# A change to a kernel

A Trainium2 kernel in raw Bass. Each change is traced through the code before it is run; then its result is given, and at the end why.

## The inputs

From the reference program:

~~~python
kernel_name = 'mk_xattn_seq_d4_seqx_r8_7bd52a'
~~~

The reference program's inputs, by name, type and shape:

~~~text
x: float32 [32, 56, 256]
ctx_2048: float32 [32, 1500, 256]
mask_Bx1xSxS2_ff0: float32 [32, 1, 56, 1500]
mask_BxS2_ik0: int32 [32, 1500]
L0_xattn_Wq: float32 [256, 256]
L0_xattn_bq: float32 [256]
L0_xattn_Wk: float32 [256, 64]
L0_xattn_bk: float32 [64]
L0_xattn_Wv: float32 [256, 64]
L0_xattn_bv: float32 [64]
L0_xattn_Wo: float32 [256, 256]
L0_xattn_bo: float32 [256]
L0_xattn_gamma: float32 [256]
L0_xattn_beta: float32 [256]
L1_xattn_ln1_w: float32 [256]
L1_xattn_ln1_b: float32 [256]
L1_xattn_ln2_w: float32 [256]
L1_xattn_ln2_b: float32 [256]
L1_xattn_maa_x: float32 [256]
L1_xattn_maa_w1: float32 [256, 160]
L1_xattn_maa_w2: float32 [5, 32, 256]
L1_xattn_maa_stack: float32 [5, 256]
L1_xattn_time_decay: float32 [256]
L1_xattn_decay_w1: float32 [256, 64]
L1_xattn_decay_w2: float32 [64, 256]
L1_xattn_faaaa: float32 [32, 8]
L1_xattn_Wr: float32 [256, 256]
L1_xattn_Wk: float32 [256, 256]
L1_xattn_Wv: float32 [256, 256]
L1_xattn_Wg: float32 [256, 256]
L1_xattn_Wo: float32 [256, 256]
L1_xattn_gn_w: float32 [256]
L1_xattn_gn_b: float32 [256]
L1_xattn_ffn_maa_k: float32 [256]
L1_xattn_ffn_maa_r: float32 [256]
L1_xattn_ffn_Wk: float32 [256, 256]
L1_xattn_ffn_Wr: float32 [256, 256]
L1_xattn_ffn_Wv: float32 [256, 256]
L2_xattn_q_w: float32 [256, 256]
L2_xattn_q_b: float32 [256]
L2_xattn_kv_w: float32 [256, 512]
L2_xattn_kv_b: float32 [512]
L2_xattn_out_w: float32 [256, 256]
L2_xattn_out_b: float32 [256]
L2_xattn_postnorm_w: float32 [256]
L2_xattn_mlp_w1: float32 [256, 1024]
L2_xattn_mlp_b1: float32 [1024]
L2_xattn_mlp_w2: float32 [1024, 256]
L2_xattn_mlp_b2: float32 [256]
L3_xattn_ln1_w: float32 [256]
L3_xattn_ln1_b: float32 [256]
L3_xattn_ln2_w: float32 [256]
L3_xattn_ln2_b: float32 [256]
L3_xattn_maa_x: float32 [256]
L3_xattn_maa_w1: float32 [256, 160]
L3_xattn_maa_w2: float32 [5, 32, 256]
L3_xattn_maa_stack: float32 [1, 5, 256]
L3_xattn_time_decay: float32 [256]
L3_xattn_td_w1: float32 [256, 64]
L3_xattn_td_w2: float32 [64, 256]
L3_xattn_u: float32 [32, 8, 1]
L3_xattn_Wr: float32 [256, 256]
L3_xattn_Wk: float32 [256, 256]
L3_xattn_Wv: float32 [256, 256]
L3_xattn_Wg: float32 [256, 256]
L3_xattn_Wo: float32 [256, 256]
L3_xattn_gn_w: float32 [256]
L3_xattn_gn_b: float32 [256]
L3_xattn_ffn_maa_k: float32 [256]
L3_xattn_ffn_maa_r: float32 [256]
L3_xattn_Wfk: float32 [256, 256]
L3_xattn_Wfr: float32 [256, 256]
L3_xattn_Wfv: float32 [256, 256]
~~~

## The kernel

This version passes the check below. Parts that the changes do not touch are left out, as marked.

~~~python
import numpy as np
from contextlib import ExitStack
import concourse.bass as bass
from concourse import mybir
from concourse.alu_op_type import AluOpType as ALU
F32 = mybir.dt.float32
BF16 = mybir.dt.bfloat16
I32 = mybir.dt.int32
ACT = mybir.ActivationFunctionType
AX_X = mybir.AxisListType.X
P = 128
B, L, E = 32, 56, 256
S = 1500
KC = E // P
T = B * L
PAIRS = B // 2
HALF = 64
NEG_BIG = -3.0e38
# ... lines 19 to 68 left out
def wait_apart(eng, passed, which, value):
    eng.wait_ge(which, value)
# ... lines 71 to 79 left out
def layer0(nc, x_nat, a, passed):
# ... lines 81 to 83 left out
    with ExitStack() as ctx:
# ... lines 85 to 122 left out
        ps = ctx.enter_context(nc.psum_tensor("ps_a", [P, 8, 512], F32))
# ... lines 124 to 152 left out
        def load_q(sp, b, to, which):
            for h in range(2):
                sp.dma_start(to[h * SROWS // 2:(h + 1) * SROWS // 2, :, h],
                             q_view[h, bass.ds(b, 1)].rearrange("o p j n -> p (o j) n")).then_inc(which, 16)
# ... lines 157 to 169 left out
        def two_banks(bank, rows=P):
# ... lines 171 to 177 left out
        def split_k(pool, n, kk):
# ... lines 179 to 181 left out
            pool.tensor_copy(k_piece[:, 0], kk).then_inc(hi_done, 1)
            wait_apart(pool, passed, hi_done, n + 1)
            pool.tensor_tensor(k_rest[:], kk, k_piece[:, 0], ALU.subtract).then_inc(rest_done, 1)
# ... lines 185 to 212 left out
        def early_sp(sp):
# ... lines 214 to 220 left out
            for dst, src in ((ident, a["ident"]), (bo, a["bo"]), (x_nat, a["x_nat"]),
# ... lines 222 to 255 left out
        def early_dve(dve):
# ... lines 257 to 263 left out
            for c in range(CHUNKS):
                for g in range(G):
# ... lines 266 to 269 left out
                    dve.tensor_scalar(q32[c % 2][:, :, g * L:(g + 1) * L],
                                      ps[0:KVH * HD, Q_BANKS[g], 0:CW].rearrange("p (b l) -> p b l", l=L),
                                      bq[:, g:g + 1], float(HD) ** -0.5, ALU.add, ALU.mult).then_inc(q_add, 1)
# ... lines 273 to 278 left out
            dve.tensor_tensor(x_nat[:], x_nat[:], bo[:].unsqueeze(1).to_broadcast([P, PAIRS, E]),
                              ALU.add).then_inc(x_bias, 1)
# ... lines 281 to 294 left out
        def used(kind, n, i):
            return {"row": (row_read, ROWS * n + i + 1), "kv": (kv_read, NKV * n + i + 1), "turn": (vt_read, n + 1),
                    "den": (inv_done, n + 1), "out": (x_done, n + 1), "neg": (flag_done, n + 1)}[kind]
        def room(pe, b, at):
            at -= 2
            while not isinstance(b, int) or b >= -2:
# ... lines 301 to 304 left out
                if there(kind, b + off):
                    wait_apart(pe, passed, *used(kind, b + off, i))
# ... lines 307 to 338 left out
        def pe_body(pe, b, par):
# ... lines 340 to 364 left out
            def values(n, t, which):
                _, rows = tokens(t)
                if t == 0:
                    pe.wait_ge(vt_read, n + 1)
                    if not known or n > 0:
                        pe.wait_ge(acc_read, n)
                pe.wait_ge(probs_done, UNITS * n + NJ * (t + 1))
                for h in range(2):
                    for j in range(NJ):
                        lhs = vp[which][0:rows, t].rearrange("p k c -> p (k c)")[:, 64 * j + 16 * h:64 * j + 16 * h + 32]
                        mm = pe.matmul(ps[32 * j:32 * j + 32, ACC, 0:QW], lhs, probs[t % 2][0:rows, j, h],
                                       start=(t == 0 and h == 0), stop=(t == NT - 1), skip_group_check=True)
                mm.then_inc(pv_mm, 1)
            def rows(n, u, which, bank):
# ... lines 379 to 384 left out
                for i in range(2):
                    at = slice(c * SU + i * SC, c * SU + (i + 1) * SC)
                    mm = pe.matmul(ps[0:2 * L, bank + i, 0:SC], q_row[which][:, j, h, gp * 2 * L:(gp + 1) * 2 * L],
                                   ks[which][0:SROWS, j, at], start=True, stop=True)
# ... lines 389 to 428 left out
            for t in range(NT):
# ... lines 430 to 432 left out
                if t == 0 and prev:
                    values(b - 1, NT - 1, nx)
                if t > 0 and cur:
                    values(b, t - 1, par)
# ... lines 437 to 479 left out
        def dve_body(dve, b, par):
            known = isinstance(b, int)
            nx = 1 - par
            def reduce_rows(n, u, which, bank):
# ... lines 484 to 487 left out
                dve.tensor_tensor_reduce(
                    out=masked[:, u % 2], in0=two_banks(bank, 2 * L), in1=in_two(mask[which][:, c * SU:(c + 1) * SU]),
                    scale=1.0, scalar=NEG_BIG, op0=ALU.add, op1=ALU.max,
                    accum_out=part_max[:, r, c:c + 1]).then_inc(row_read, 1)
            def pieces(n):
# ... lines 493 to 498 left out
                dve.scalar_tensor_tensor(neg_piece[:, 0], row_max[:], -1.0, ones[0:2 * L].to_broadcast([2 * L, NR]),
                                         ALU.mult, ALU.mult).then_inc(chain, 1)
                dve.wait_ge(chain, k + 2)
                dve.scalar_tensor_tensor(neg_rest[:], row_max[:], -1.0, neg_piece[:, 0], ALU.mult,
# ... lines 503 to 507 left out
            for at, (t, pos, kind, off, i) in enumerate(FRONT_UNITS):
# ... lines 509 to 530 left out
                elif kind == "out":
# ... lines 532 to 534 left out
                    rows = x_nat[first:first + L, bass.ds(tile, 1), :].rearrange("p o e -> p (o e)")
                    dve.tensor_tensor(rows, ps[first:first + L, bank, 0:E], rows, ALU.add).then_inc(x_done, 1)
# ... lines 537 to 543 left out
        def pool_body(pool, b, par):
            known = isinstance(b, int)
            nx = 1 - par
            if there("row", b - 1):
# ... lines 548 to 550 left out
                pool.tensor_tensor(o_n[:], o_raw[:], den_inv[:], ALU.mult).then_inc(norm_done, 1)
# ... lines 552 to 589 left out
CB = 8
CP = CB // 2
N = CB * L
H, HS = 32, 8
MIX = (1, 0, 2, 3, 4)
VEC = ("ln1_w", "ln1_b", "ln2_w", "ln2_b", "maa_x", "m0", "m1", "m2", "m3", "m4", "td", "gn_w", "gn_b", "u",
       "fmk", "fmr")
LN_EPS = 1e-5
# ... lines 598 to 603 stand in the diff
CHUNKS_R = B // CB
def product_order(xt_at):
    out = []
    for c in range(-1, CHUNKS_R):
        n = c + 1
        now, ahead = c >= 0, n < CHUNKS_R
# ... lines 610 to 615 stand in the diff
                    out += [("xt", k, n) for k in range(KC)]
            out.append(("bonus", 1, c))
            out += [("mean", k, c) for k in range(KC)]
# ... lines 619 to 625 stand in the diff
def rwkv(nc, x_nat, a, tag, after_layer0, passed):
    sems = []
    with ExitStack() as ctx:
        def sb(name, shape, dt=F32):
            return ctx.enter_context(nc.sbuf_tensor(f"{tag}_{name}", shape, dt))
        def sem(name):
            sems.append(ctx.enter_context(nc.semaphore(f"{tag}_{name}")))
            return sems[-1]
# ... lines 634 to 639 left out
        wr, wk, wv, wg, wo, fk, fr, fv = [sb(n, [P, KC, E]) for n in "wr wk wv wg wo fk fr fv".split()]
# ... lines 641 to 647 left out
        loads = [(w1, tag + "w1"), (w2, tag + "w2"), (dw1, tag + "dw1"),
                 (dw2, tag + "dw2"), (wr, tag + "wr"), (wk, tag + "wk"), (wv, tag + "wv"), (wg, tag + "wg"),
                 (wo, tag + "wo"), (fk, tag + "fk"), (fr, tag + "fr"), (fv, tag + "fv"), (vsel, "vsel"),
                 (osel, "osel"), (head_sum, "head_sum"), (head_mean, "head_mean"), (s0, "s0")]
        if after_layer0:
# ... lines 653 to 655 left out
        stats = [sb(f"stats{i}", [P, CP, 6]) for i in range(2)]
        mv = [sb(f"mv{i}", [P, CP, 2]) for i in range(2)]
        sd = [sb(f"sd{i}", [P, CP]) for i in range(2)]
        rstd = [sb(f"rstd{i}", [P, CP]) for i in range(2)]
        shift = [sb(f"shift{i}", [P, CP]) for i in range(2)]
        xhat, xhat2 = [sb(n, [P, CP, E]) for n in ("xhat", "xhat2")]
        xn, xn2 = [sb(n, [P, KC, N]) for n in ("xn", "xn2")]
# ... lines 663 to 686 left out
        relu = sb("relu", [P, KC, N])
        kk = sb("kk", [P, KC, N + 8])
        r_th = sb("r_th", [P, 2, 2 * E])
        rv = sb("rv", [P, 2, 2 * E])
        ps = ctx.enter_context(nc.psum_tensor(f"ps_{tag}", [P, 8, 512], F32))
        made = {n: sem(n + "_made") for n in PRODUCTS}
        used = {n: sem(n + "_used") for n in PRODUCTS}
        names = ("first_loaded loaded preset stat0 stat1 stat2 aggr0 aggr1 aggr2 sd0 sd1 sd2 r0 r1 r2 z0 z1 z2 ln0a ln0b ln0c xhat1 xhat2 "
# ... lines 695 to 701 stand in the diff
            bank[unit] = n % 6
            before[unit] = order[n - 6] if n >= 6 else None
        Y_BANKS = (6, 7)
        def v(k, name):
            i = VEC.index(name)
            return vec[:, k, i:i + 1]
        def by_batch(ap):
            return ap.rearrange("p (b l) -> p b l", l=L)
        with nc.Block() as block:
# ... lines 711 to 718 left out
            def _(pe):
# ... lines 720 to 722 left out
                def room(unit):
                    if before[unit]:
                        name, i, c = before[unit]
                        pe.wait_ge(used[name], PRODUCTS[name] * c + i + 1)
                def out(unit, rows=P, n=N):
                    return ps[0:rows, bank[unit], 0:n]
                def project(unit, c, w_sb, x_sb, m):
# ... lines 730 to 733 left out
                    mm.then_inc(made[unit[0]], 1)
                def natural_rows_of(unit, c, x_sb, w_sb):
# ... lines 736 to 744 left out
                    mm.then_inc(made[unit[0]], 1)
                def turn(unit, rows):
                    room(unit)
                    for g in range(CP):
                        mm = pe.transpose(ps[:, bank[unit], g * P:(g + 1) * P],
                                          rows[:, g, unit[1] * P:(unit[1] + 1) * P], ident[:])
                    mm.then_inc(made[unit[0]], 1)
                def products():
                    for unit in order:
                        name, i, c = unit
                        if name == "xt":
                            pe.wait_ge(s["xhat1"], CP * (c + 1))
                            turn(unit, xhat)
                        elif name == "xt2":
                            pe.wait_ge(s["xhat2"], CP * (c + 1))
                            turn(unit, xhat2)
                        elif name == "lora":
# ... lines 762 to 765 left out
                        elif name == "mix":
                            j = MIX[i // 2]
                            pe.wait_ge(used["lora"], 2 * (c + 1))
                            room(unit)
                            pe.matmul(out(unit), w2[:, j, (i % 2) * P:(i % 2 + 1) * P], th[:, j // 4, :],
                                      start=True, stop=True).then_inc(made["mix"], 1)
# ... lines 772 to 776 left out
                        elif name == "dec2":
                            pe.wait_ge(used["dec1"], c + 1)
                            room(unit)
                            pe.matmul(out(unit), dw2[:, i * P:(i + 1) * P], hw[:], start=True,
                                      stop=True).then_inc(made["dec2"], 1)
                        elif name == "vb":
                            k, j = i // HS, i % HS
                            if j == 0:
                                pe.wait_ge(used["val"], 2 * c + k + 1)
# ... lines 786 to 788 left out
                            pe.matmul(by_batch(out(unit))[:, :, 1:L], vsel[:, j], by_batch(vt[:, k])[:, :, 0:L - 1],
                                      start=True, stop=True).then_inc(made["vb"], 1)
                            if i >= SUM_LAG:
                                sum_state(c, i - SUM_LAG)
                        elif name == "bonus":
                            pe.wait_ge(s["ruk"], 2 * c + i + 1)
                            room(unit)
                            pe.matmul(out(unit), head_sum[:], ruk[:, i], start=True, stop=True)\
                              .then_inc(made["bonus"], 1)
# ... lines 798 to 800 left out
                        elif name == "mean":
                            pe.wait_ge(used["y"], 2 * c + i + 1)
                            room(unit)
                            pe.matmul(out(unit), head_mean[:], yo[:, i], start=True, stop=True)\
                              .then_inc(made["mean"], 1)
                        elif name == "var":
                            pe.wait_ge(s["sq"], 2 * c + i + 1)
                            room(unit)
                            pe.matmul(out(unit), head_mean[:], sq[:, i], start=True, stop=True)\
                              .then_inc(made["var"], 1)
# ... lines 811 to 813 left out
                        elif name == "fk":
                            pe.wait_ge(s["xk2"], 2 * (c + 1))
                            project(unit, c, fk, xk2, i)
                        elif name == "fr":
                            pe.wait_ge(s["xr2"], 2 * (c + 1))
                            natural_rows_of(unit, c, xr2, fr)
                        elif name == "fv":
                            pe.wait_ge(s["kk"], 2 * (c + 1))
                            natural_rows_of(unit, c, kk, fv)
                def sum_state(c, i):
                    k, j = divmod(i, HS)
                    if j == 0 and c > 0:
                        pe.wait_ge(used["y"], 2 * c + k - 1)
# ... lines 827 to 832 left out
            def _(act):
                act.wait_ge(s["first_loaded"], 16 * len(first_loads))
                act.wait_ge(s["preset"], 6 + KC)
                def deviation(c, n, which):
                    act.wait_ge(s[f"aggr{n}"], CP * (c + 1))
                    own = n // 2
                    act.activation(sd[own][:], mv[own][:, :, 1], ACT.Sqrt, bias=eps[:, which:which + 1])\
                       .then_inc(s[f"sd{n}"], 1)
                def read(name, c, i, out_ap, func, in_ap=None, **more):
                    act.wait_ge(made[name], PRODUCTS[name] * c + i + 1)
                    in_ap = ps[:, bank[name, i, c], 0:N] if in_ap is None else in_ap
                    return act.activation(out_ap, in_ap, func, **more)
                def turned(c, name, to, scale, bias):
                    for k in range(KC):
# ... lines 847 to 857 stand in the diff
                def decay(c):
                    read("dec1", c, 0, hw[:], ACT.Tanh).then_inc(used["dec1"], 1)
                    for k in range(KC):
                        read("dec2", c, k, dec_e[:, k], ACT.Exp, bias=v(k, "td")).then_inc(used["dec2"], 1)
                    if c > 0:
                        act.wait_ge(s["state"], 16 * c)
                    for k in range(KC):
                        act.wait_ge(used["dec2"], 2 * c + k + 1)
                        act.activation(by_batch(w[:, k])[:, :, 1:L], by_batch(dec_e[:, k])[:, :, 0:L - 1], ACT.Exp,
                                       scale=-1.0).then_inc(s["dec_w"], 1)
                    for k in range(KC):
                        read("key", c, k, kt[:, k, :, 1:L + 1], ACT.Copy,
                             by_batch(ps[:, bank["key", k, c], 0:N])).then_inc(used["key"], 1)
# ... lines 871 to 878 stand in the diff
                            act.activation(sq[:, k], dev[:, k], ACT.Square).then_inc(s["sq"], 1)
                    if more:
                        for i in range(2):
                            read("lora", n, i, th[:, i], ACT.Tanh).then_inc(used["lora"], 1)
                    if now:
                        for k in range(KC):
                            read("var", c, k, gsd[:, k], ACT.Sqrt, bias=eps[:, 0:1]).then_inc(used["var"], 1)
                    if more:
                        decay(n)
                        if c >= 0:
                            act.wait_ge(used["bonus"], 2 * (c + 1))
                        copies(n, "val", vt)
                    if now:
                        deviation(c, 2, 0)
                    if more:
                        if c >= 0:
                            act.wait_ge(s["rs"], 16 * (c + 1))
                        copies(n, "rec", rt)
                    if now:
                        turned(c, "xt2", xn2, "ln2_w", "ln2_b")
# ... lines 899 to 910 stand in the diff
                dve.wait_ge(s["preset"], 6 + KC)
                def rows_of(c):
                    return x_nat[:, c * CP:(c + 1) * CP, :]
                def spread(c, n):
                    own = n // 2
                    for g in range(CP):
                        dve.bn_stats(stats[own][:, g], rows_of(c)[:, g]).then_inc(s[f"stat{n}"], 1)
                    dve.wait_ge(s[f"stat{n}"], CP * (c + 1))
                    for g in range(CP):
                        dve.bn_aggr(mv[own][:, g], stats[own][:, g]).then_inc(s[f"aggr{n}"], 1)
                def normalize(c, n, to, done):
# ... lines 922 to 925 left out
                    dve.scalar_tensor_tensor(shift[own][:], mv[own][:, :, 0], -1.0, rstd[own][:], ALU.mult, ALU.mult)\
                       .then_inc(s[f"z{n}"], 1)
                    dve.wait_ge(s[f"z{n}"], c + 1)
                    for g in range(CP):
                        dve.tensor_scalar(to[:, g], rows_of(c)[:, g], rstd[own][:, g:g + 1], shift[own][:, g:g + 1],
                                          ALU.mult, ALU.add).then_inc(s[done], 1)
                def scaled(c):
                    dve.wait_ge(s["ln0a"], CP * (c + 1))
                    dve.tensor_tensor(xhat[:], xhat[:], ln0_g[:].unsqueeze(1).to_broadcast([P, CP, E]), ALU.mult)\
                       .then_inc(s["ln0b"], 1)
                def shifted(c):
                    dve.wait_ge(s["ln0b"], c + 1)
                    dve.tensor_tensor(rows_of(c), xhat[:], ln0_b[:].unsqueeze(1).to_broadcast([P, CP, E]), ALU.add)\
                       .then_inc(s["ln0c"], 1)
                    dve.wait_ge(s["ln0c"], c + 1)
                def token_shift(c, row, xa, xb):
                    name, xn_of, sx_of = ("xt", xn, sx) if row == 1 else ("xt2", xn2, sx2)
                    dve.wait_ge(used[name], 2 * (c + 1))
# ... lines 944 to 946 left out
                       .then_inc(s[xa], 1)
                    dve.tensor_tensor(s4[:, :, :, 0], st[:, row][:, :, c * CB:(c + 1) * CB], x4[:, :, :, 0],
                                      ALU.subtract).then_inc(s[xb], 1)
                    dve.wait_ge(s[xa], c + 1)
                    dve.wait_ge(s[xb], c + 1)
                def toward_lora(c):
                    for k in range(KC):
                        dve.scalar_tensor_tensor(xx[:, k], sx[:, k], v(k, "maa_x"), xn[:, k], ALU.mult, ALU.add)\
# ... lines 955 to 961 stand in the diff
                    elif what == "norm0":
                        normalize(c, 0, xhat, "ln0a")
                    elif what == "gain0":
                        scaled(c)
                    elif what == "bias0":
                        shifted(c)
                    elif what == "stat1":
                        spread(c, 1)
                    elif what == "norm1":
                        normalize(c, 1, xhat, "xhat1")
                    elif what == "shift":
                        token_shift(c, 1, "sxa", "sxb")
                    elif what == "lora":
                        toward_lora(c)
                def part_of(c, n):
                    j = MIX[n]
                    for k in range(KC):
                        dve.wait_ge(made["mix"], 10 * c + 2 * n + k + 1)
                        if n >= 2:
                            dve.wait_ge(s["mixed"], 5 * c + n - 1)
                        dve.scalar_tensor_tensor(part[:, n % 2, k], ps[:, bank["mix", 2 * n + k, c], 0:N],
                                                 v(k, f"m{j}"), sx[:, k], ALU.add, ALU.mult).then_inc(used["mix"], 1)
                def head_output(c, k):
                    dve.wait_ge(made["bonus"], 2 * c + k + 1)
                    dve.tensor_tensor(cv[:, k], ps[:, bank["bonus", k, c], 0:N], vt[:, k], ALU.mult)\
                       .then_inc(used["bonus"], 1)
# ... lines 988 to 993 stand in the diff
                        if i < KC * HS:
                            k, j = divmod(i, HS)
                            dve.wait_ge(made["vb"], 16 * c + i + 1)
                            if i >= 3:
                                dve.wait_ge(s["state"], 16 * c + i - 2)
                            dve.tensor_tensor(by_batch(kv[:, i % 3]), kt[:, k, :, 0:L],
                                              by_batch(ps[:, bank["vb", i, c], 0:N]), ALU.mult).then_inc(used["vb"], 1)
                        if i >= 1:
                            m = i - 1
                            k = m // HS
                            dve.wait_ge(used["vb"], 16 * c + m + 1)
                            if m >= 3:
                                dve.wait_ge(s["rs"], 16 * c + m - 2)
                            dve.tensor_tensor_scan(state[:, m % 3], w[:, k], kv[:, m % 3], 0.0, ALU.mult, ALU.add)\
                               .then_inc(s["state"], 1)
                        if i == HS + SUM_LAG:
# ... lines 1010 to 1015 stand in the diff
                        dve.wait_ge(made["mean"], 2 * c + k + 1)
                        dve.tensor_tensor(dev[:, k], yo[:, k], ps[:, bank["mean", k, c], 0:N], ALU.subtract)\
                           .then_inc(used["mean"], 1)
                def group_inverse(c, k):
                    dve.wait_ge(used["var"], 2 * c + k + 1)
                    dve.reciprocal(grs[:, k], gsd[:, k]).then_inc(s["grs"], 1)
                def group_norm(c, k):
                    dve.wait_ge(s["grs"], 3 * (2 * c + k) + 1)
                    dve.tensor_tensor(yo[:, k], dev[:, k], grs[:, k], ALU.mult).then_inc(s["grs"], 1)
                    dve.wait_ge(s["grs"], 3 * (2 * c + k) + 2)
                    dve.tensor_scalar(yo[:, k], yo[:, k], v(k, "gn_w"), v(k, "gn_b"), ALU.mult, ALU.add)\
                       .then_inc(s["grs"], 1)
                    dve.wait_ge(s["grs"], 3 * (2 * c + k) + 3)
                    dve.scalar_tensor_tensor(og[:, k, 0:N], yo[:, k], 0.5, gt[:, k], ALU.mult, ALU.mult)\
                       .then_inc(s["og"], 1)
                def add_attention(c):
                    for i in range(2):
                        dve.wait_ge(made["att"], 2 * c + i + 1)
                        two = x_nat[:, c * CP + 2 * i:c * CP + 2 * i + 2, :]
                        dve.tensor_tensor(two, ps[:, bank["att", i, c], :].rearrange("p (g e) -> p g e", g=2), two,
                                          ALU.add).then_inc(used["att"], 1)
                    dve.wait_ge(used["att"], 2 * (c + 1))
                def bonus_rows(c):
                    dve.wait_ge(used["rec"], 2 * (c + 1))
                    for k in range(KC):
                        dve.scalar_tensor_tensor(by_batch(ruk[:, k]), by_batch(rt[:, k]), v(k, "u"),
                                                 kt[:, k, :, 1:L + 1], ALU.mult, ALU.mult)\
                           .then_inc(s["ruk"], 1)
                def gates(c):
                    for k in range(KC):
                        dve.wait_ge(made["gate"], 2 * c + k + 1)
                        dve.wait_ge(s["g_th"], 2 * c + k + 1)
                        dve.scalar_tensor_tensor(gt[:, k], g_th[:, k], 1.0, ps[:, bank["gate", k, c], 0:N],
                                                 ALU.add, ALU.mult).then_inc(used["gate"], 1)
                def toward_ffn(c):
                    token_shift(c, 0, "sx2a", "sx2b")
                    for name, dst, vname in (("xk2", xk2, "fmk"), ("xr2", xr2, "fmr")):
# ... lines 1053 to 1070 stand in the diff
                    if now:
                        scan(c)
                        deviations(c)
                    else:
                        for step in range(KC * HS):
                            ahead(n, step)
                    if more:
                        part_of(n, 0)
                    if now:
                        group_inverse(c, 0)
                    if more:
                        part_of(n, 1)
                    if now:
                        group_norm(c, 0)
                        group_inverse(c, 1)
                    if more:
                        part_of(n, 2)
                    if now:
                        group_norm(c, 1)
                    if more:
                        part_of(n, 3)
                    if now:
                        add_attention(c)
                        spread(c, 2)
                    if more:
                        part_of(n, 4)
                    if now:
                        normalize(c, 2, xhat2, "xhat2")
                    if more:
                        bonus_rows(n)
                    if now:
# ... lines 1102 to 1108 stand in the diff
                sets = [(eps[:, 0:1], LN_EPS), (eps[:, 1:2], 1e-6), (w[:], 0.0), (og[:, :, N:N + 8], 0.0),
                        (xr2[:, :, N:N + 8], 0.0), (kk[:, :, N:N + 8], 0.0)] + \
                    [(kt[:, k, :, 0], 1.0) for k in range(KC)]
                for n, (where, value) in enumerate(sets):
                    pool.memset(where, value).then_inc(s["preset"], 1)
                    pool.wait_ge(s["preset"], n + 1)
                pool.wait_ge(s["loaded"], 16 * len(loads))
                def mixes(c):
                    for n in range(len(MIX)):
                        pool.wait_ge(used["mix"], 10 * c + 2 * n + 2)
                        if n >= 2:
# ... lines 1120 to 1143 stand in the diff
NT2 = S // ST
NQ = 4
PARTS = ((0, 1, 2), (3,))
SQ = S // NQ
TQ = SQ // ST
NP = NH2 // 2
SLOT = NH2 // KC * L
TILES = NQ * TQ + 1
# ... lines 1152 to 1160 left out
def every_quarter(nc, y_nat, a, passed, shared, path_of, mb_scr, sems, hold):
    ident, identb, kv_w, kv_b, qt, x_t, out_w, head_scale, odd_mask, bias_t, ps = shared
    with ExitStack() as ctx:
# ... lines 1164 to 1220 left out
        def sp_body(sp, b, par, one, two, three):
            ahead = not isinstance(b, int) or b + 1 < B
            if two:
# ... lines 1224 to 1236 left out
            if ahead:
                load_last(sp, b + 1, 1 - par)
        def arrived(eng, b, par, q, which):
            if q == NQ - 1:
                eng.wait_ge((ctx_last_in, mb_last_in)[which][par], 8 * (b - par) + 16)
                return ctx_last[par], mb_last[par]
            uses = 2 * b + q // 2 if q % 2 == 0 else b
            eng.wait_ge((ctx_in, mb_in)[which][q % 2], 16 * (uses + 1))
            return ctx_q[q % 2], mb[q % 2]
        def pe_body(pe, b, par, one, two, three):
            old = 1 - par
            if two:
# ... lines 1249 to 1302 left out
            def values(part):
                first, end = part[0] * TQ, (part[-1] + 1) * TQ
                for tile in range(first, end + 1):
                    if tile < end:
                        scores(1 + tile, ST, slice(tile * ST, (tile + 1) * ST))
                    if tile > first:
                        sums(tile, ST, tile - 1)
            if one:
# ... lines 1311 to 1313 left out
                if two:
# ... lines 1315 to 1331 left out
            if two:
# ... lines 1333 to 1343 left out
            if two:
                sums(0, L, NT2)
                for part in PARTS:
                    values(part)
        def act_body(act, b, par, one, two, three):
            def exps(n, rows, bias):
# ... lines 1350 to 1352 left out
                more = {} if bias is None else {"bias": bias}
                for k in range(KC):
                    wait_apart(act, passed, sc_mm, KC * at + k + 1)
                    act.activation(probs[0:rows, (1 - par + n) % 2, k], ps[0:rows, 4 + k, 0:SLOT], ACT.Exp, **more)\
# ... lines 1357 to 1367 left out
            if two:
# ... lines 1369 to 1371 left out
            if two:
# ... lines 1373 to 1376 left out
        def dve_body(dve, b, par, one, two, three):
# ... lines 1378 to 1381 left out
            def quarter(q):
# ... lines 1383 to 1389 left out
                for p in range(NP):
# ... lines 1391 to 1393 left out
                    dve.tensor_tensor_reduce(
                        out=masked[:, p % 2], in0=ps[0:2 * L, (2 + p) % 4, 0:SQ], in1=mask_add[:], scale=1.0,
                        scalar=NEG_BIG, op0=ALU.add, op1=ALU.max,
                        accum_out=part_max[:, p, q:q + 1]).then_inc(row_rd, 1)
            if two:
# ... lines 1399 to 1402 left out
            if one:
                if plus(b - 1):
                    dve.wait_ge(sc_mm, KC * TILES * (b - 1))
                dve.tensor_tensor(q_blk[par][:],
                                  qt[:, :, bass.ds(b * L, L)].unsqueeze(2).to_broadcast([P, KC, 8, L]),
                                  head_scale[:].unsqueeze(1).unsqueeze(3).to_broadcast([P, KC, 8, L]), ALU.mult)\
# ... lines 1409 to 1427 left out
                dve.tensor_scalar(neg_piece[:, 0], row_max[:], -1.0, None, ALU.mult).then_inc(chain, 1)
                dve.wait_ge(chain, k + 2)
                dve.scalar_tensor_tensor(neg_rest[:], row_max[:], -1.0, neg_piece[:, 0], ALU.mult,
# ... lines 1431 to 1435 left out
            if three:
# ... lines 1437 to 1441 left out
                dve.tensor_tensor(rows, ps[first:first + L, 0, 0:E], rows, ALU.add).then_inc(y_done, 1)
        def pool_body(pool, b, par, one, two, three):
# ... lines 1444 to 1450 left out
            if three:
# ... lines 1452 to 1454 left out
                pool.tensor_tensor(num[:], num[:], den[:], ALU.mult).then_inc(o_sem, 1)
                wait_apart(pool, passed, o_sem, done + 1)
                pool.tensor_scalar(o_even[:], num[:, :, 0], odd_mask[:, 0:1], None, ALU.mult).then_inc(o_sem, 1)
                wait_apart(pool, passed, out_mm, b - 1)
                pool.tensor_scalar(o[:], num[:, :, 1], odd_mask[:, 1:2], None, ALU.mult).then_inc(o_sem, 1)
                pool.wait_ge(o_sem, done + 3)
                pool.tensor_tensor(o[:], o[:], o_even[:], ALU.add).then_inc(o_sem, 1)
# ... lines 1462 to 1516 left out
def last_quarter(nc, y_nat, a, passed, shared, path_of, mp_scr, sems, hold):
    ident, kv_w, kv_b, qt, x_t, q_sel, v_b, out_w2, ps = shared
    with ExitStack() as ctx:
# ... lines 1520 to 1579 left out
        def make_q(pool, n, par):
            if not isinstance(n, int) or n >= 2:
                wait_apart(pool, passed, row_mm, 8 * (n - 1))
            pool.tensor_tensor(q_two[par][:], qt[:, :, bass.ds(n * L, L)].unsqueeze(2).to_broadcast([P, KC, 2, L]),
                               q_sel[:].unsqueeze(1).unsqueeze(3).to_broadcast([P, KC, 2, L]),
                               ALU.mult).then_inc(q_made, 1)
        def place_latents(pool, n, par):
            pool.tensor_copy(context[par][:, :, SQ:SQ + L], x_t[:, :, bass.ds(n * L, L)]).then_inc(lat_in, 1)
        def pe_body(pe, b, par):
            known = isinstance(b, int)
            cur, nxt, prev = there(b), there(b + 1), there(b - 1)
            def rows(n, which, u):
# ... lines 1592 to 1601 left out
                pe.matmul(ps[0:2 * L, ROW[u % 2], 0:TF], q_two[which][on, k].rearrange("p h l -> p (h l)"),
                          kt[which][on, k], start=True, stop=True).then_inc(row_mm, 1)
            def turn(t, k):
                if t == 0:
                    wait_apart(pe, passed, exp_done, 8 * b + 4 * k + 4)
                read = 4 * b + t
                if not known or read > 0:
                    wait_apart(pe, passed, (turn_act, turn_dve)[k], read)
# ... lines 1610 to 1613 left out
            def keys(n, which, m):
                if m == 0:
                    wait_apart(pe, passed, ctx_in[which], loads_of(n, which))
# ... lines 1617 to 1621 left out
                for k in range(KC):
                    mm = pe.matmul(ps[:, KV[m], 0:TF], kv_w[:, k, m * P:(m + 1) * P], context[which][:, k],
                                   start=(k == 0), stop=(k == KC - 1))
                mm.then_inc(kv_mm, 1)
            def values(n, which, i):
                wait_apart(pe, passed, k_read, 2 * n + 1 + i)
                for j in range(2):
                    t = 2 * i + j
                    for k in range(KC):
                        mm = pe.matmul(ps[0:VT, KV[i], j * E:(j + 1) * E], context[which][:, k, t * VT:(t + 1) * VT],
                                       kv_w[:, k, E:2 * E], start=(k == 0), stop=(k == KC - 1))
                mm.then_inc(kv_mm, 1)
            def weigh(n, which, t):
# ... lines 1635 to 1640 left out
                for k in range(KC):
                    for i in range(4):
                        p = 4 * k + i
                        mm = pe.matmul(ps[32 * i:32 * i + 32, ACC, k * 2 * L:(k + 1) * 2 * L],
                                       v[which][:, t, p * 32:p * 32 + 32],
# ... lines 1646 to 1648 left out
            for s in range(NV):
# ... lines 1650 to 1675 left out
                if s in (1, 2) and nxt:
                    values(b + 1, 1 - par, s - 1)
# ... lines 1678 to 1683 left out
        def act_body(act, b, par):
            known = isinstance(b, int)
            cur, nxt, prev = there(b), there(b + 1), there(b - 1)
            def key_rows(n, which, m):
# ... lines 1688 to 1690 left out
                act.activation(kt[which][:, m], ps[:, KV[m], 0:TF], ACT.Identity, bias=kv_b[:, m:m + 1])\
                   .then_inc(k_read, 1)
            for s in range(NV):
# ... lines 1694 to 1704 left out
                if nxt:
                    for u in (2 * s, 2 * s + 1):
# ... lines 1707 to 1711 left out
                        act.activation(probs[1 - par][:, u], masked[:, u % 4], ACT.Exp, scale=-1.0,
# ... lines 1713 to 1718 left out
        def dve_body(dve, b, par):
            known = isinstance(b, int)
            cur, nxt, prev = there(b), there(b + 1), there(b - 1)
            for s in range(NV):
# ... lines 1723 to 1727 left out
                if nxt:
                    if s == 0:
                        wait_apart(dve, passed, mp_in[1 - par], loads_of(b + 1, 1 - par))
                    for u in (2 * s, 2 * s + 1):
# ... lines 1732 to 1735 left out
                        dve.tensor_tensor_reduce(
                            out=masked[:, u % 4], in0=ps[0:2 * L, ROW[u % 2], 0:TF], in1=mp[1 - par][:], scale=1.0,
                            scalar=-NEG_BIG, op0=ALU.add, op1=ALU.min,
# ... lines 1739 to 1744 left out
                if s in (1, 2) and nxt:
# ... lines 1746 to 1749 left out
                    dve.tensor_tensor(v[1 - par][:, 2 * i:2 * i + 2, :],
                                      ps[0:VT, KV[i], :].rearrange("p (t e) -> p t e", t=2),
                                      v_b[0:VT].unsqueeze(1).to_broadcast([VT, 2, E]), ALU.add).then_inc(v_read, 1)
                if s == 1 and prev:
# ... lines 1754 to 1757 left out
                    dve.tensor_tensor(o_two[:, :, :, at:at + L], o_raw[:],
                                      ps[:, LAST, 0:OUT_AT].rearrange("p (k h l) -> p k h l", k=KC, h=2),
                                      ALU.mult).then_inc(o_done, 1)
                if s == 3 and par == 0 and prev:
                    wait_apart(dve, passed, out_mm, b + 2)
                    rows = y_nat[0:HALF + L, bass.ds((b - 2) // 2, 1), :].rearrange("p o e -> p (o e)")
                    dve.tensor_tensor(rows, ps[0:HALF + L, LAST, OUT_AT:OUT_AT + E], rows, ALU.add).then_inc(y_done, 2)
# ... lines 1765 to 1812 left out
def latent_attention(nc, x_nat, y_nat, a, passed):
# ... lines 1814 to 1816 left out
    with ExitStack() as ctx:
# ... lines 1818 to 1847 left out
        ps = ctx.enter_context(nc.psum_tensor("ps_c", [P, 8, 512], F32))
# ... lines 1849 to 1852 left out
        with ExitStack() as early:
            loaded, turned, copied, made, kept, neg, act_row, act_t, fl, bt, yb, mb_out = [
                sem("0_" + n)
                for n in "loaded turned copied made kept neg act_row act_t fl bt yb mb_out".split()]
# ... lines 1857 to 1859 left out
            with nc.Block() as block:
# ... lines 1861 to 1870 left out
                def _(pe):
                    pe.wait_ge(loaded, 16 * len(loads))
                    for c in range(4):
                        for k in range(KC):
                            for g in range(G4):
                                mm = pe.transpose(ps[:, 2 * c + k, g * P:(g + 1) * P],
                                                  x_nat[:, c * G4 + g, k * P:(k + 1) * P], ident[:])
                            mm.then_inc(turned, 1)
                    for n, (c, m) in enumerate(UNITS):
# ... lines 1880 to 1884 left out
                        mm.then_inc(made, 1)
# ... lines 1886 to 1889 left out
                def _(act):
                    act.wait_ge(loaded, 16 * len(loads))
                    for c in range(4):
                        for k in range(KC):
                            act.wait_ge(turned, 2 * c + k + 1)
# ... lines 1895 to 1897 left out
                    for n, (c, m) in enumerate(UNITS):
                        act.wait_ge(made, n + 1)
# ... lines 1900 to 1902 left out
                def _(dve):
                    dve.wait_ge(loaded, 16 * len(loads))
                    dve.tensor_copy(identb[:], ident[:]).then_inc(bt, 1)
                    dve.tensor_scalar(mask_b[:], mask_i[:], 0.0, MASKED, ALU.is_equal, ALU.mult).then_inc(neg, 1)
                    dve.tensor_scalar(mask_p[:], mask_i[:], 0.0, -MASKED, ALU.is_equal, ALU.mult).then_inc(neg, 1)
# ... lines 1908 to 1910 left out
                    dve.tensor_scalar(bias_t[:], mask_ti[:], 0.0, MASKED, ALU.is_equal, ALU.mult).then_inc(bt, 1)
                    dve.tensor_tensor(y_nat[:], x_nat[:], out_b[:].unsqueeze(1).to_broadcast([P, PAIRS, E]),
                                      ALU.add).then_inc(yb, 1)
# ... lines 1914 to 1919 left out
                    dve.tensor_scalar(path[:, 1:2], path[:, 0:1], -1.0, 1.0, ALU.mult, ALU.add).then_inc(fl, 1)
# ... lines 1921 to 1928 left out
def mlp(nc, x_nat, y_nat, a):
    GM = 4
    NM = GM * P
    with ExitStack() as ctx:
# ... lines 1933 to 1950 left out
        ps = ctx.enter_context(nc.psum_tensor("ps_m", [P, 8, 512], F32))
        sems = loaded, preset, squared, rms_set, rrms_set, based, normed, turned, yt_set, hid_mm, hid, out_mm, out_rd = [
            ctx.enter_context(nc.semaphore("m_" + n)) for n in
            "loaded preset squared rms_set rrms_set based normed turned yt_set hid_mm hid out_mm out_rd".split()]
        def later(c):
            return not isinstance(c, int) or c > 0
        with nc.Block() as block:
# ... lines 1958 to 1966 left out
            def _(pe):
# ... lines 1968 to 1976 left out
                with laps(nc, pe, 0, PAIRS // GM) as c:
                    for k in range(KC):
# ... lines 1979 to 1981 left out
                        mm.then_inc(turned, 1)
# ... lines 1983 to 1997 left out
            def _(act):
# ... lines 1999 to 2005 left out
                act.activation(rms[:], sum_sq[:], ACT.Sqrt, scale=1.0 / E, bias=eps[:]).then_inc(rms_set, 1)
                act.wait_ge(loaded, 16 * len(loads))
                with laps(nc, act, 0, PAIRS // GM) as c:
                    for k in range(KC):
                        act.wait_ge(turned, KC * c + k + 1)
                        act.activation(yt[:, k], ps[:, k], ACT.Identity, scale=norm_w[:, k:k + 1]).then_inc(yt_set, 1)
# ... lines 2012 to 2018 left out
            def _(dve):
                dve.wait_ge(loaded, 16 * len(loads))
                dve.tensor_tensor(x_nat[:], x_nat[:], b2[:].unsqueeze(1).to_broadcast([P, PAIRS, E]),
                                  ALU.add).then_inc(based, 1)
# ... lines 2023 to 2026 left out
                def normalise(c, g):
                    if later(c):
                        dve.wait_ge(turned, KC * c)
                    tile = bass.ds(c * GM + g, 1)
                    dve.tensor_scalar(yn[:, g], y_nat[:, tile, :].rearrange("p o e -> p (o e)"), rrms[:, tile], None,
                                      ALU.mult).then_inc(normed, 1)
                def output_rows(c):
                    dve.wait_ge(out_mm, c + 2)
                    for i in range(2):
                        rows = x_nat[:, bass.ds(c * GM + 2 * i, 2), :].rearrange("p g e -> p (g e)")
                        dve.tensor_tensor(rows, ps[:, 6 + i], rows, ALU.add).then_inc(out_rd, 1)
# ... lines 2038 to 2052 left out
def layout(i):
    d = {}
    x, c = i["x"], i["ctx_2048"]
    d["x_nat"] = natural_rows(x)
# ... lines 2057 to 2081 left out
    for tag, src, n in (("b", "L1_xattn_", {"u": "faaaa", "dw1": "decay_w1", "dw2": "decay_w2", "fk": "ffn_Wk",
                                           "fr": "ffn_Wr", "fv": "ffn_Wv"}),
                        ("d", "L3_xattn_", {"u": "u", "dw1": "td_w1", "dw2": "td_w2", "fk": "Wfk", "fr": "Wfr",
                                           "fv": "Wfv"})):
        m = i[src + "maa_stack"].reshape(5, E)
        vec = {"ln1_w": i[src + "ln1_w"], "ln1_b": i[src + "ln1_b"], "ln2_w": i[src + "ln2_w"],
# ... lines 2088 to 2104 left out
        for k, name in (("wr", "Wr"), ("wk", "Wk"), ("wv", "Wv"), ("wg", "Wg"), ("wo", "Wo"), ("fk", n["fk"]),
                        ("fr", n["fr"]), ("fv", n["fv"])):
# ... lines 2107 to 2139 left out
def program(nc, a, out):
    with nc.sbuf_tensor("x_nat", [P, PAIRS, E], F32) as x_nat, nc.semaphore("stored") as stored, \
            nc.semaphore("passed") as passed:
        layer0(nc, x_nat, a, passed)
        rwkv(nc, x_nat, a, "b", True, passed)
        with nc.sbuf_tensor("y_nat", [P, PAIRS, E], F32) as y_nat:
            latent_attention(nc, x_nat, y_nat, a, passed)
            mlp(nc, x_nat, y_nat, a)
        rwkv(nc, x_nat, a, "d", False, passed)
        with nc.Block() as block:
            @block.sync
            def _(sp):
                for par in range(2):
                    sp.dma_start(out.rearrange("(g r) l e -> r l g e", r=2)[par],
                                 x_nat[HALF * par:HALF * par + L]).then_inc(stored, 16)
# ... lines 2155 to 2172 left out
~~~

## The check

Each version is built for the chip and then run in the instruction-level simulator with its race detector on. The run must end, and the outputs must be finite and agree with the reference within bounds. A version can fail by a data race, a semaphore race, a deadlock, NaN or inf, wrong values, a read of memory that it has not written, or a refusal by the build. The simulator fills memory that was never written with NaN and refuses most reads of bytes that still belong to an earlier tile.

## Change 1, to the kernel above

~~~diff
--- before.py
+++ after.py
@@ -598,6 +598,7 @@
 SUM_LAG = 4
 PRODUCTS = {"xt": 2, "lora": 2, "mix": 10, "dec1": 1, "dec2": 2, "key": 2, "val": 2, "rec": 2, "gate": 2,
             "vb": 16, "bonus": 2, "y": 2, "mean": 2, "var": 2, "att": 2, "xt2": 2, "fk": 2, "fr": 2, "fv": 2}
+TAIL = {1: "fk", 4: "fr", 7: "fv"}
 TOGETHER = (("lora", 1, 2), ("var", 0, 2), ("mix", 1, 4), ("dec1", 1, 1), ("mix", 1, 2), ("dec2", 1, 2), ("key", 1, 2),
             ("mix", 1, 2), ("att", 0, 2), ("val", 1, 2), ("mix", 1, 2), ("rec", 1, 2), ("xt2", 0, 2), ("gate", 1, 2),
             ("fk", 0, 2), ("fr", 0, 2), ("fv", 0, 2))
@@ -610,6 +611,8 @@
         if now:
             for i in range(KC * HS):
                 out.append(("vb", i, c))
+                if c >= 1 and i in TAIL:
+                    out += [(TAIL[i], k, c - 1) for k in range(KC)]
                 if i == HS + 1:
                     out.append(("bonus", 0, c))
                 if ahead and i == xt_at:
@@ -619,7 +622,7 @@
         elif ahead:
             out += [("xt", k, n) for k in range(KC)]
         for name, which, count in TOGETHER:
-            if (now, ahead)[which]:
+            if (now, ahead)[which] and (name not in TAIL.values() or not ahead):
                 done = sum(1 for u in out if u[0] == name and u[2] == c + which)
                 out += [(name, done + i, c + which) for i in range(count)]
     return out
@@ -695,7 +698,7 @@
                  "sxa sxb xx part mixed state rs ruk sq grs og xk2 xr2 "
                  "sx2a sx2b kk x2 dec_w g_th summed").split()
         s = {n: sem(n) for n in names}
-        XT_AT = 12 if after_layer0 else 9
+        XT_AT = 12
         order = product_order(XT_AT)
         bank, before = {}, {}
         for n, unit in enumerate(order):
@@ -847,11 +850,12 @@
                         src = ps[:, bank[name, k, c], :].rearrange("p (b l) -> p b l", l=HALF)[:, :, 0:L]
                         read(name, c, k, by_batch(to[:, k]), ACT.Identity, src, scale=v(k, scale),
                              bias=v(k, bias)).then_inc(used[name], 1)
-                def ahead(c):
-                    if after_layer0:
-                        deviation(c, 0, 1)
-                    deviation(c, 1, 0)
-                    turned(c, "xt", xn, "ln1_w", "ln1_b")
+                def ffn(c):
+                    for k in range(KC):
+                        read("fk", c, k, relu[:, k], ACT.Relu).then_inc(used["fk"], 1)
+                    for i in range(2):
+                        read("fr", c, i, r_th[:, i], ACT.Tanh, ps[:, bank["fr", i, c], :], scale=0.5)\
+                            .then_inc(used["fr"], 1)
                 def copies(c, name, dst):
                     for k in range(KC):
                         read(name, c, k, dst[:, k], ACT.Copy).then_inc(used[name], 1)
@@ -871,8 +875,13 @@
                 for c in range(-1, CHUNKS_R):
                     n = c + 1
                     now, more = c >= 0, n < CHUNKS_R
+                    if more and after_layer0:
+                        deviation(n, 0, 1)
+                    if c >= 1:
+                        ffn(c - 1)
                     if more:
-                        ahead(n)
+                        deviation(n, 1, 0)
+                        turned(n, "xt", xn, "ln1_w", "ln1_b")
                     if now:
                         for k in range(KC):
                             act.wait_ge(used["mean"], 2 * c + k + 1)
@@ -899,12 +908,8 @@
                     if more:
                         for k in range(KC):
                             read("gate", n, k, g_th[:, k], ACT.Tanh, scale=0.5).then_inc(s["g_th"], 1)
-                    if now:
-                        for k in range(KC):
-                            read("fk", c, k, relu[:, k], ACT.Relu).then_inc(used["fk"], 1)
-                        for i in range(2):
-                            read("fr", c, i, r_th[:, i], ACT.Tanh, ps[:, bank["fr", i, c], :], scale=0.5)\
-                                .then_inc(used["fr"], 1)
+                    if now and not more:
+                        ffn(c)
             @block.vector
             def _(dve):
                 dve.wait_ge(s["first_loaded"], 16 * len(first_loads))
@@ -955,7 +960,7 @@
                            .then_inc(s["xx"], 1)
                 def ahead(c, step):
                     steps = {1: "stat0", 3: "norm0", 4: "gain0", 5: "bias0", 7: "stat1", 9: "norm1", 14: "shift",
-                             15: "lora"} if after_layer0 else {3: "stat1", 5: "norm1", 12: "shift", 13: "lora"}
+                             15: "lora"} if after_layer0 else {7: "stat1", 9: "norm1", 14: "shift", 15: "lora"}
                     what = steps.get(step)
                     if what == "stat0":
                         spread(c, 0)
@@ -988,6 +993,18 @@
                     dve.wait_ge(s["summed"], 16 * c + HS * (k + 1))
                     dve.wait_ge(used["bonus"], 2 * c + k + 1)
                     dve.tensor_tensor(yo[:, k], ps[:, Y_BANKS[k], 0:N], cv[:, k], ALU.add).then_inc(used["y"], 1)
+                def add_ffn(c):
+                    for i in range(2):
+                        dve.wait_ge(made["fv"], 2 * c + i + 1)
+                        dve.wait_ge(used["fr"], 2 * c + i + 1)
+                        dve.scalar_tensor_tensor(rv[:, i], r_th[:, i], 1.0, ps[:, bank["fv", i, c], :], ALU.add,
+                                                 ALU.mult).then_inc(used["fv"], 1)
+                    for i in range(2):
+                        dve.wait_ge(used["fv"], 2 * c + i + 1)
+                        two = x_nat[:, c * CP + 2 * i:c * CP + 2 * i + 2, :]
+                        dve.scalar_tensor_tensor(two, rv[:, i].rearrange("p (g e) -> p g e", g=2), 0.5, two,
+                                                 ALU.mult, ALU.add).then_inc(s["x2"], 1)
+                    dve.wait_ge(s["x2"], 2 * (c + 1))
                 def scan(c):
                     dve.wait_ge(s["dec_w"], 2 * (c + 1))
                     for i in range(KC * HS + 1):
@@ -1010,6 +1027,8 @@
                             head_output(c, 0)
                         if c + 1 < CHUNKS_R:
                             ahead(c + 1, i)
+                        if c >= 1 and i == 10:
+                            add_ffn(c - 1)
                     head_output(c, 1)
                 def deviations(c):
                     for k in range(KC):
@@ -1053,18 +1072,6 @@
                         for k in range(KC):
                             dve.scalar_tensor_tensor(dst[:, k, 0:N], sx2[:, k], v(k, vname), xn2[:, k], ALU.mult,
                                                      ALU.add).then_inc(s[name], 1)
-                def add_ffn(c):
-                    for i in range(2):
-                        dve.wait_ge(made["fv"], 2 * c + i + 1)
-                        dve.wait_ge(used["fr"], 2 * c + i + 1)
-                        dve.scalar_tensor_tensor(rv[:, i], r_th[:, i], 1.0, ps[:, bank["fv", i, c], :], ALU.add,
-                                                 ALU.mult).then_inc(used["fv"], 1)
-                    for i in range(2):
-                        dve.wait_ge(used["fv"], 2 * c + i + 1)
-                        two = x_nat[:, c * CP + 2 * i:c * CP + 2 * i + 2, :]
-                        dve.scalar_tensor_tensor(two, rv[:, i].rearrange("p (g e) -> p g e", g=2), 0.5, two,
-                                                 ALU.mult, ALU.add).then_inc(s["x2"], 1)
-                    dve.wait_ge(s["x2"], 2 * (c + 1))
                 for c in range(-1, CHUNKS_R):
                     n = c + 1
                     now, more = c >= 0, n < CHUNKS_R
@@ -1102,7 +1109,7 @@
                         toward_ffn(c)
                     if more:
                         gates(n)
-                    if now:
+                    if now and not more:
                         add_ffn(c)
             @block.gpsimd
             def _(pool):
@@ -1120,24 +1127,25 @@
                             name = ("dec1", "key", "val")[n - 2]
                             pool.wait_ge(made[name], PRODUCTS[name] * (c + 1))
                         pool.tensor_tensor(mixed[:, n % 2], part[:, n % 2], xn[:], ALU.add).then_inc(s["mixed"], 1)
+                def squares(c):
+                    for k in range(KC):
+                        pool.wait_ge(used["fk"], 2 * c + k + 1)
+                        pool.tensor_tensor(kk[:, k, 0:N], relu[:, k], relu[:, k], ALU.mult).then_inc(s["kk"], 1)
                 def read_outs(c):
                     pool.wait_ge(used["rec"], 2 * (c + 1))
                     for m in range(KC * HS):
+                        if m == 2 and c >= 1:
+                            squares(c - 1)
                         pool.wait_ge(s["state"], 16 * c + m + 1)
                         if m >= 4:
                             pool.wait_ge(s["summed"], 16 * c + m - 3)
                         pool.tensor_tensor(rs[:, m % 4], rt[:, m // HS], state[:, m % 3], ALU.mult).then_inc(s["rs"], 1)
-                def squares(c):
-                    for k in range(KC):
-                        pool.wait_ge(used["fk"], 2 * c + k + 1)
-                        pool.tensor_tensor(kk[:, k, 0:N], relu[:, k], relu[:, k], ALU.mult).then_inc(s["kk"], 1)
                 for c in range(-1, CHUNKS_R):
                     if c >= 0:
                         read_outs(c)
                     if c + 1 < CHUNKS_R:
                         mixes(c + 1)
-                    if c >= 0:
-                        squares(c)
+                squares(CHUNKS_R - 1)
         clear(nc, sems)
 NH2, HD2 = 16, 16
 ST = 125
~~~

### Trace

1. Hunks in order.
 - Constants: `TAIL` is new, keyed by `vb` index.
 - `product_order`: fk, fr, fv of chunk c-1 enter the `vb` run of chunk c. `TOGETHER` keeps them only when `not ahead`. This moves banks 0 to 5 and `before`.
 - `XT_AT` is 12 for both tags.
 - ACT: `ahead` becomes inline code and `ffn` is new (relu, r_th, `used["fk"]`, `used["fr"]`).
 - DVE: the tag d steps move to 7, 9, 14, 15. `add_ffn` (rv, x_nat, `used["fv"]`, `x2`) moves to scan step 10 of the next chunk, and stays at the end only for the last chunk.
 - Pool: `squares` (kk) moves inside `read_outs` at m == 2, with one final call.

2. Unit counts. CHUNKS_R = 32/8 = 4, so c runs -1..3.
 - c = -1 and c = 0 emit no tail unit.
 - c = 1, 2, 3 emit chunks 0, 1, 2 through `out += [(TAIL[i], k, c - 1) for k in range(KC)]`.
 - c = 3 has `ahead` false, so `TOGETHER` emits chunk 3 with `done` = 0.
 - Each of fk, fr, fv therefore appears twice per chunk in ascending chunk order. The thresholds `PRODUCTS[name] * c + i + 1` hold, and every `bank[...]` key exists.

3. Banks for c = 1, indexed from the end of c = 0: rec0 0, rec1 1, xt2_0 2, xt2_1 3, gate0 4, gate1 5, vb0 6, vb1 7, fk0 8, fk1 9, vb2 10, vb3 11, vb4 12, fr0 13, fr1 14, vb5 15, vb6 16, vb7 17, fv0 18, fv1 19, vb8 20, vb9 21, bonus0 22, vb10 23, vb11 24, vb12 25, xt0 26, xt1 27, vb13 28, vb14 29, vb15 30, bonus1 31, mean0 32, mean1 33.
 Predecessors six back: fk0 to xt2_0, vb2 to gate0, fr0 to vb1, fr1 to fk0, vb5 to fk1, fv0 to vb4, fv1 to fr0, vb8 to fr1, vb11 to fv0, vb12 to fv1, xt0 to vb8, vb13 to bonus0, bonus1 to vb12.
 Each `used` increment sits on the read that empties that bank, so no printed PSUM access shares a bank unordered. The Y banks 6 and 7 lie outside `n % 6`.

4. Does vb11 deadlock against `add_ffn`? PE holds vb11 until `used["fv"]` reaches 2(c-1)+1. DVE reaches `if c >= 1 and i == 10` after needing `made["vb"]` only up to 16c+11, which is vb10, issued before vb11. `add_ffn(c-1)` then waits for `made["fv"]`, issued after vb7, and `used["fr"]` from ACT. DVE asks for vb11 only at i = 11. The step number 10 is the last that works, and it does work.

5. Does ACT stall the front? For tag b, c = 1: `deviation(n, 0, 1)` waits for aggr0 = 8, from DVE step 1, which needs only vb1.
 `ffn(0)` then waits for fk. Its `xk2` was made by `toward_ffn(0)`, and its bank was freed by `used["xt2"]`; both belong to the previous iteration.
 fr follows vb4 and `sum_state(c, 0)`. That needs `used["y"]` 2c-1 (the previous chunk) and presumably the first `rs`, its remaining lines being left out. Pool supplies rs 0 and 1 before `squares`.
 fr1 needs fk0's `used`, which ACT gives before reading fr. After `ffn`, `deviation(n, 1, 0)` serves DVE step 9. DVE steps 3 and 5 need only sd0, issued earlier. Tag d lacks the first deviation, and its step 9 depends on the same path. No cycle.

6. Does Pool's `squares` at m == 2 block the scan? Scan m = 5 at DVE i = 6 needs rs 16c+3, behind `squares`. `squares` waits for `used["fk"]` 2(c-1)+k+1, which ACT gives after vb1 and DVE step 1. PE needs rs for `sum_state(1)` after vb5, also fed after that point. fv waits for `kk` 2c (chunk c-1 gives 2(c-1+1)), satisfied by this call. For c = 1 the values are 1 and 2, for c = 3 they are 5 and 6, and the final call gives 7 and 8.

7. Overwrites on relu, kk and r_th.
 - relu: ACT writes chunk c-1 after `made["fk"]`. On PE, fv of chunk c-2 came earlier and waited for `kk` 2(c-1), so the Pool reads are finished.
 - kk: `squares(c-1)` follows `used["fk"]`, following fk of c-1, which follows fv of c-2. The Trainium skill's TensorE page states that MATMULs start and complete in program order, so fv has read kk.
 - r_th: ACT writes chunk c-1 after `made["fr"]`. PE passed vb11 and vb12 of iteration c-1, which waited for both `used["fv"]` of c-2. For chunk 3, vb11 and vb12 of iteration 3 waited for chunk 2. Closed.

8. xk2 and xr2 now live into the next scan. `toward_ffn(c)` rewrites them late in iteration c. DVE has by then waited for `made["fv"]` 2c in `add_ffn(c-1)`, and fk and fr precede fv on PE, so the reads are over.
 xn2: ACT's `turned(c, "xt2", ...)` follows PE's xt2 of c, which comes after PE passed `xk2` and `xr2` 2c, so DVE's reads of xn2 are finished.
 Whether any of these buffers aliases another is in lines 663 to 686, left out.

9. x_nat: `add_ffn(c-1)` writes tiles 4(c-1)..4(c-1)+3. Meanwhile the ahead steps touch rows of c+1, and `add_attention(c)` touches rows of c. The last earlier readers of rows c-1 are `normalize(c-1, 2, ...)`, on the same engine and waited through xt2. rv is read after `used["fv"]` and rewritten after `wait_ge(s["x2"], 2 * (c + 1))`. Operands and shapes are the moved code's own: one PSUM input beside SBUF r_th. Chunk 3 is added by `if now and not more`.

10. Tag d with xt at 12: norm1 at step 9 makes xhat before PE reaches xt. xt0 waits for vb8 and xt1 for vb9, both read by i = 9. DVE needs `used["xt"]` only at step 14, and vb13 at i = 13 needs bonus0, read in `head_output(c, 0)` at i = 12. That wants summed 16c+8, whose eighth sum follows vb11. xhat, mv and sd turn over in the same wait order. In c = -1 all 16 steps run, so 7, 9, 14, 15 all occur.

11. Removed waits: DVE no longer waits for fv at the end of each chunk. g_th and gate remain covered: vb2 and vb3 wait for `used["gate"]` when c is 1 or more, and vb4 and vb5 do in c = 0. rt and vt keep their own `rs` and `bonus` waits. The names `ahead` (ACT) and `squares` have no stale caller.

12. Weighing: no printed line leaves a race or a cycle. The riskiest new access is the fv bank reused by vb11, closed by `used["fv"]` in `add_ffn` at i == 10, before DVE asks for vb11. What remains is possible aliasing in the omitted allocations. The forecast is a pass.

Verdict before the run: it passes the check (chance of passing: 88 in 100).

### Result

The version passed the check. It also gave the right result on a Trainium2 chip.

## Why change 1 passed

A near version deadlocked:

~~~text
DeadlockException: Deadlock detected!
simulate(): machine quiescent with 37 timeline(s) still parked — deadlock:
  core 0 I-15775: parked on SemWait { wait: SyncWait { sync_type: semaphore, id: 186, ant_name: Some("b_fv_used"), wait_mode: sem_ge_imm, wait_value: Some(1), wait_reg: None }, receive_overhead_ns: 29 }
  core 0 I-16561: parked on SemWait { wait: SyncWait { sync_type: semaphore, id: 149, ant_name: Some("b_xt_made"), wait_mode: sem_ge_imm, wait_value: Some(5), wait_reg: None }, receive_overhead_ns: 8 }
[cut]
~~~

From that version to this one:

~~~diff
--- before.py
+++ after.py
@@ -1028,5 +1028,5 @@
                         if c + 1 < CHUNKS_R:
                             ahead(c + 1, i)
-                        if c >= 1 and i == 11:
+                        if c >= 1 and i == 10:
                             add_ffn(c - 1)
                     head_output(c, 1)
~~~

The tightest point is where `add_ffn(c - 1)` sits in the scan. With `TAIL` placing fv after vb7, the unit six places before vb11 is the first fv unit. PE's `room` therefore holds vb11 until `used["fv"]` reaches 2(c-1)+1. That increment comes only from `add_ffn`, which `if c >= 1 and i == 10` runs. By then DVE has asked only for `made["vb"]` 16c+11, which is vb10 and stands ahead of vb11 on PE. `add_ffn` waits on fv and on `used["fr"]`, both of which can arrive without vb11.

In the near version the call is at `i == 11`. DVE first waits for `made["vb"]` 16c+12, which is vb11, while vb11 waits for the `add_ffn` behind that wait. The message has a wait on `b_fv_used` for 1, the value for c = 1, likely PE's `room` for vb11. The wait on `b_xt_made` for 5 is 2·2+0+1, likely ACT's `turned` for chunk 2, whose xt stands after vb12 on PE. DVE's own wait is not in the printed part of the message. The deciding rule is the code's six-bank rotation, `before[unit] = order[n - 6]`.

The trace in hindsight. The forecast was right. Step 4 decided it, with step 3's table: fv0 at 18, vb11 at 24, and DVE asking for vb11 only at i = 11. It called 10 the last step that works, and the near run confirms that 11 fails.

Step 5 has a wrong number. For c = 1 the call is `deviation(n, 0, 1)` with n = 2, and its wait `CP * (c + 1)` is 4·3 = 12, not 8; 8 is the value one iteration earlier. DVE step 1 of the same scan supplies it, so the conclusion stands.

Step 6 has one false line: "PE needs rs for sum_state(1) after vb5, also fed after that point". `squares` runs at `m == 2`, so rs 0 and 1 precede it, as step 5 says; index 2 is the first behind it. No cycle follows either way.

Steps 5 and 8 leaned on left-out lines, for `sum_state`'s waits and for possible aliasing. The pass found no fault in either.

To carry over. When a consumer is moved into a loop whose products rotate through a fixed set of PSUM banks, find the product that reuses the consumer's bank. Check that the consumer runs before its own engine first waits for that product.
